# A change to a kernel

A Trainium2 kernel in raw Bass. Each change is traced through the code before it is run; then its result is given, and at the end why.

## The inputs

The reference program's inputs, by name, type and shape:

~~~text
x: float32 [8, 512, 512]
ctx_2048: float32 [8, 64, 512]
mask_BxS2_ik0: int32 [8, 64]
g_xattn: float32 [1]
g_ffn: float32 [1]
L0_xattn_Wq: float32 [512, 512]
L0_xattn_bq: float32 [512]
L0_xattn_Wk: float32 [512, 512]
L0_xattn_bk: float32 [512]
L0_xattn_Wv: float32 [512, 512]
L0_xattn_bv: float32 [512]
L0_xattn_Wo: float32 [512, 512]
L0_xattn_bo: float32 [512]
L0_xattn_ln_gamma: float32 [512]
L0_xattn_ln_beta: float32 [512]
L0_xattn_residual_scale: float32 []
L0_ffn_gate_w: float32 [2048, 512]
L0_ffn_gate_b: float32 [2048]
L0_ffn_val_w: float32 [2048, 512]
L0_ffn_val_b: float32 [2048]
L0_ffn_out_w: float32 [512, 2048]
L0_ffn_out_b: float32 [512]
~~~

## The kernel

This version passes the check below. Parts that the changes do not touch are left out, as marked.

~~~python
import math
from contextlib import ExitStack
import concourse.bass as bass
from concourse import mybir
F32 = mybir.dt.float32
F16 = mybir.dt.float16
BF16 = mybir.dt.bfloat16
I32 = mybir.dt.int32
ALU = mybir.AluOpType
ACT = mybir.ActivationFunctionType
AX = mybir.AxisListType.X
P = 128
# ... lines 13 to 19 left out
HALF = 1536.0
# ... lines 21 to 26 left out
ROUND = 12582912.0 + 0x6600
class Signal:
    def __init__(self, sem, per, first=0):
        self.sem, self.per, self.first = sem, per, first
    def count(self, row, n):
        return (row - self.first) * self.per + n
def build(nc, x, ctx_in, mask, g_x, g_f, Wq, bq, Wk, bk, Wv, bv, Wo, bo, ln_g, ln_b, res_scale,
          gate_w, gate_b, val_w, val_b, out_w, out_b, out):
    B, S, D = x.shape
    T = ctx_in.shape[1]
    F = gate_w.shape[0]
    NH = 16
    HD = D // NH
    KC = D // P
    FC = F // P
    NT = S // P
    CW = 512
    NCH = F // CW
# ... lines 45 to 50 left out
    with es:
        es.enter_context(nc.allow_non_contiguous_dma(reason="small tables"))
        def sb(name, shape, dt=F32):
            return es.enter_context(nc.sbuf_tensor(name, shape, dt))
        def sem(name):
            return es.enter_context(nc.semaphore(name))
        def per_row(name, per, first=0):
            return Signal(sem(name), per, first)
# ... lines 59 to 74 left out
        k_cut = area(3).bitcast(F16).rearrange("p (two n) -> p two n", two=2)
# ... lines 76 to 81 left out
        q_parts = room(6).bitcast(F16).rearrange("p (j s) -> p j s", j=NPAIR)
        def high_low(n):
            both = room(n).bitcast(F16).rearrange("p (two k s) -> p two k s", two=2, k=KC)
# ... lines 85 to 87 left out
        cT_both, hT_both = (room(n).bitcast(F16).rearrange("p (k s) -> p k s", k=2 * KC) for n in (7, 8))
# ... lines 89 to 91 left out
        xq32 = room(11)[:, 0:D]
        c_tok = room(11)[:, 2 * D:].rearrange("p (t d) -> p t d", t=2)
        q_whole = c_tok
        hidT = [r.bitcast(F16).rearrange("p (k n) -> p k n", k=FC) for r in (room(2)[:, 0:2 * D], room(3)[:, 2 * D:])]
        hid16 = room(2)[:, 2 * D:].bitcast(F16)
# ... lines 97 to 104 left out
        wq_hi, wq_lo, wo_hi, wo_lo = (sb(n, [P, KC, D], F16) for n in ("wq_hi", "wq_lo", "wo_hi", "wo_lo"))
# ... lines 106 to 109 left out
        unused_abs = valb_b[:, :].bitcast(F16)
        x0 = [xa[:, 0, :], xa[:, 1, :], room(4)[:, 0:D], room(4)[:, D:2 * D]]
        row_max_at = sb("row_max", [1, 5])
        unused_abs_out_w = room(4)[:, 0:2 * D].bitcast(F16)
# ... lines 114 to 126 left out
        kcur = sb("kcur", [P, 2 * NPAIR, 2 * T], F16)
        vcur = sb("vcur", [P, NPAIR, 2 * HD + 2])
        den_inv = sb("den_inv", [P, NT, NH])
        delta = sb("delta", [P, D])
# ... lines 131 to 136 stand in the diff
        ones = sb("ones", [P, P])
        bq_c = sb("bq_c", [P, KC])
# ... lines 139 to 163 left out
        round_c = sb("round_c", [P, 3])
# ... lines 165 to 173 left out
        xscale = sb("xscale", [P, NT])
# ... lines 175 to 180 left out
        psum = es.enter_context(nc.psum_tensor("psum", [P, 8 * CW], F32))
        bank = [psum[:, i * CW:(i + 1) * CW] for i in range(8)]
        psG, psV, psA = bank[0:2], bank[2:4], bank[4:6]
        psT, psO = bank[6], bank[7]
        psPV = psum[:, 4 * CW:6 * CW].rearrange("p (j n) -> p j n", j=NPAIR)
        psPV_first = [psum[:, i * CW:(i + 2) * CW].rearrange("p (j n) -> p j n", j=NPAIR) for i in (0, 2)]
        def half(b):
            return b[:, :].bitcast(F16)
        row_bank, all_max = psT[0:1, P:2 * P], psT[:, 0:5]
        def first_c_bank(t):
            return psA[1] if t % 2 else psT
        def low(ap):
            return ap.bitcast(F16).rearrange("p (n two) -> p n two", two=2)[:, :, 0]
# ... lines 194 to 225 left out
        s_met_sp, s_met_dve, s_met_pool = (sem(f"{e}_waits_met") for e in ("sync", "vector", "pool"))
# ... lines 227 to 273 left out
        xs_ready = per_row("x_scales", NT)
        iv_ready = per_row("inverse_scales", NT)
        iv_part = per_row("inverse_scale_part", NT * PARTS)
# ... lines 277 to 284 stand in the diff
        vb_ready = per_row("val_biased", NT * BIASED_BY_VECTOR)
        hid_ready = per_row("hidden_ready", NT * NCH)
# ... lines 287 to 295 left out
        iT_ready = per_row("inverse_rows_ready", NT)
# ... lines 297 to 303 left out
        def wait(eng, signal, row, n):
            value = signal.count(row, n)
            if isinstance(value, int) and value <= 0:
                return
            eng.wait_ge(signal.sem, value)
        def wait_alone(eng, met, signal, row, n):
            wait(eng, signal, row, n)
            eng.sem_inc(met, 1)
# ... lines 312 to 325 left out
        def ahead(row, t, n):
            return row + (t + n) // NT, (t + n) % NT
# ... lines 328 to 336 left out
        SETUP_BANKS = 4
        IN_TURN = [(name, k) for name in ("wk", "wv", "ctx", "keys", "values", "wq", "wo") for k in range(KC)]
# ... lines 339 to 344 left out
        def _(sp):
# ... lines 346 to 354 left out
            def normed_x(row, t):
                last, u = ahead(row, t, -2)
                wait_alone(sp, s_met_sp, lo_ready, last, u + 1)
                sp.dma_start(xa[:, t % 2, :], x[row, t * P:(t + 1) * P, :]).then_inc(xa_loaded[t % 2].sem, 16)
            def load_keys(row):
                if row is not FIRST + 1:
                    wait_alone(sp, s_met_sp, sc_done, row - 1, NPAIR)
# ... lines 362 to 368 left out
            def residual_x(row, t):
                last, u = ahead(row, t, -2)
                wait_alone(sp, s_met_sp, x1_ready, last, u + 1)
                sp.dma_start(xres[:, t % 2, :], x[row, t * P:(t + 1) * P, :]).then_inc(xt_loaded[t % 2].sem, 16)
            def hidden_T(row, t):
                last, u = ahead(row, t, -2)
                wait_alone(sp, s_met_sp, o_done, last, u + 1)
                for h in range(2):
                    wait_alone(sp, s_met_sp, h16_ready, row, 2 * t + h + 1)
                    sp.dma_start_transpose(hidT[t % 2][:, h * FC // 2:(h + 1) * FC // 2, :],
                                           hid16[:, h * F // 2:(h + 1) * F // 2]).then_inc(hidT_loaded.sem, 16)
            def h_T(row, t):
                if t == 0:
# ... lines 382 to 387 stand in the diff
                wait_alone(sp, s_met_sp, cl_ready, row, t + 1)
# ... lines 389 to 396 left out
            def body(b, prev, ffn, att, pre):
                a, c = b + 1, b + 2
                if b is FIRST:
# ... lines 400 to 408 left out
                    sp.wait_ge(s_wtr, 4)
# ... lines 410 to 415 stand in the diff
                    h_T(1, 3)
# ... lines 417 to 423 left out
                for t in range(NT):
                    if pre and t == 0 and (prev or not ffn):
                        for u in range(2):
                            normed_x(c, u)
                    if t < 2 and ffn:
                        residual_x(b, t + 2)
                    if t >= 2 and att:
                        residual_x(a, t - 2)
                    if t == 0 and att:
# ... lines 433 to 436 left out
                        wait_alone(sp, s_met_sp, pv_done, a - 1, NT)
# ... lines 438 to 441 left out
                    if prev if t == 0 else ffn:
                        hidden_T(*ahead(b, t, -1))
                    if pre and t in (1, 2):
# ... lines 445 to 455 stand in the diff
                wait_alone(sp, s_met_sp, y_ready, b, t + 1)
# ... lines 457 to 516 left out
        def _(pool):
# ... lines 518 to 524 left out
            G.tensor_copy(eye16[:], eye[:]).then_inc(s_eye, 1)
# ... lines 526 to 544 left out
            def update_start(row, t):
                if row is FIRST + 1 and t == 0:
                    pool.wait_ge(s_tanh, 2)
                wait(pool, xt_loaded[t % 2], row, 16 * (t // 2 + 1))
                G.tensor_tensor(xres[:, t % 2, :], xres[:, t % 2, :], beta_b[:], ALU.add).then_inc(xres_ready.sem, 1)
# ... lines 550 to 556 stand in the diff
                whole, left = inv[:, 0, :], inv[:, 1, :]
                parts = inv_cols[:, t % 2, 0:2 * PARTS * PARTS].rearrange("p (g i j) -> p g i j", g=2, j=PARTS)
# ... lines 559 to 569 left out
            def update_resid(row, t):
# ... lines 571 to 573 left out
                G.tensor_tensor(resid[:, t, :], x1, outb_b[:], ALU.add).then_inc(res_ready.sem, 1)
            def result(row, t):
                wait(pool, ys_ready, row, t + 1)
                G.tensor_tensor(resid[:, t, :], resid[:, t, :], y_part[:, t % 2, :], ALU.add).then_inc(y_ready.sem, 1)
# ... lines 578 to 585 left out
            def body(b, prev, ffn, att, pre):
# ... lines 587 to 602 left out
                if att:
# ... lines 604 to 606 left out
                for t in range(NT):
                    update = att if t == NT - 1 else ffn
                    if update:
                        update_start(*ahead(b, t, 1))
                    if pre:
                        ln1_root(c, t)
                    if prev if t < 2 else ffn:
                        result(*ahead(b, t, -2))
# ... lines 615 to 660 left out
        def _(act):
            A = nc.scalar
            def sum_abs(n, c):
# ... lines 664 to 666 left out
                A.activation(unused_abs_out_w if n == 2 else unused_abs, raw_w[n][c], ACT.Abs,
                             accum_out=wsum[:, n, c:c + 1]).then_inc(s_wabs, 1)
            def round_w(n, c):
                act.wait_ge(s_wrec, n + 1)
                A.activation(raw_w[n][c], raw_w[n][c], ACT.Identity, scale=wrec[:, n:n + 1],
                             bias=round_c[:, 0:1]).then_inc(s_wround, 1)
            def weight_copy(n, g):
                act.wait_ge(s_wtr, W_GROUPS * n + g + 1)
                A.activation(weight_T(n, g), half(gate_val_w_bank(n, g)).rearrange("p (k n) -> p k n", k=2), ACT.Identity,
                             bias=round_c[:, 1:2]).then_inc(s_wcopy, 1)
            def norm(row, t):
                wait(act, sh1, row, t + 1)
                tile = x0[t] if row is FIRST + 1 else xa[:, t % 2, :]
                A.activation(tile, tile, ACT.Identity, scale=rstd[:, 0, t:t + 1],
                             bias=shift1[:, t:t + 1]).then_inc(h_ready.sem, 1)
            def first_h_high(t):
                act.wait_ge(s_h0_tr, t + 1)
                A.copy(hT_hi[:, :, t * P:(t + 1) * P],
                       psA[t % 2].rearrange("p (k n) -> p k n", k=KC)).then_inc(s_h0_hi, 1)
            def h_high(row, t):
# ... lines 687 to 695 left out
                A.copy(both16[t % 2][:, 0:D], xa[:, t % 2, :]).then_inc(hi_ready.sem, 1)
            def body(b, prev, ffn, att, pre):
                a, c = b + 1, b + 2
                def silu(t, n):
                    if ffn and not prev and (t, n) == (1, 0):
                        act.wait_ge(s_wtr, 2 * W_GROUPS + 2)
                    wait(act, g_done, b, NCH * t + n + 1)
                    A.activation(gs[:, t % 2, n * CW:(n + 1) * CW], psG[n % 2], ACT.Silu,
                                 scale=dequant[:, t, 0:1]).then_inc(silu_done.sem, 1)
                def quant(row, t):
                    wait(act, hs_ready, row, t + 1)
                    for h in range(2):
# ... lines 708 to 721 stand in the diff
                    older, u = ahead(row, t, -2)
                    wait(act, y_ready, older, u + 1)
                    A.activation(y_part[:, t % 2, :], psO, ACT.Identity,
                                 scale=oscale[:, t:t + 1]).then_inc(ys_ready.sem, 1)
                def hidden_codes(row, t, h):
                    cols = slice(h * F // 2, (h + 1) * F // 2)
                    if h == 0:
                        last, u = ahead(row, t, -1)
                        wait(act, hidT_loaded, last, 16 * 2 * (u + 1))
                    if ffn and not prev and (t, h) == (0, 0):
                        act.wait_ge(s_wtr, 2 * W_GROUPS + 4)
                    wait(act, hq_ready, row, 2 * t + h + 1)
                    A.activation(hid16[:, cols], gs[:, t % 2, cols], ACT.Identity,
                                 bias=round_c[:, 2:3]).then_inc(h16_ready.sem, 1)
                def query(m):
# ... lines 737 to 747 left out
                    A.activation(whole, psA[(m + 1) % 2][:], ACT.Identity, scale=down_q[:, 0:1],
                                 bias=bq_c[:, m:m + 1]).then_inc(qT_ready.sem, 1)
                    wait(act, qT_ready, a, m + 1)
                    A.copy(q_parts[0:P // 2, 2 * m, :], whole[0:P // 2, :])
                    A.copy(q_parts[P // 2:, 2 * m + 1, :], whole[P // 2:, :]).then_inc(qh_ready.sem, 1)
                def exps(js):
                    for j in js:
# ... lines 755 to 757 left out
                        A.activation(probs[:, j, :], psA[(j + 1) % 2][:], ACT.Exp, scale=scur[:, 0:1],
                                     bias=scur[:, 1:2]).then_inc(p_ready.sem, 1)
                def c_high(t):
                    if b is FIRST:
                        act.wait_ge(s_c0_tr, t + 1)
                        A.copy(cT_hi[:, :, t * P:(t + 1) * P],
# ... lines 764 to 767 left out
                    elif pre:
# ... lines 769 to 772 left out
                    A.copy(both16[t % 2][:, 0:D], c_tok[:, t % 2, :]).then_inc(ch_ready.sem, 1)
                def first_row():
# ... lines 775 to 792 left out
                    c_high(3)
# ... lines 794 to 800 stand in the diff
                    h_high(1, 2)
# ... lines 802 to 820 left out
                for t in range(NT):
                    last = ahead(b, t, -1)
                    down = prev if t == 0 else ffn
# ... lines 824 to 839 stand in the diff
                            round_w(2, n - 1)
                        if ffn and not prev and (t, n) == (1, 0):
                            round_w(2, W_CHUNKS - 1)
                        if att and t == 2 and n:
                            c_high(n - 1)
                        if down and n in (CODES_AT, CODES_AT + 1):
                            hidden_codes(*last, n - CODES_AT)
                        if pre and n == 1:
                            norm(c, t)
# ... lines 849 to 860 stand in the diff
                        inverse_rows(*ahead(b, t, 1))
                    if att and t == 2:
                        c_high(NT - 1)
                    if ffn and not prev and t == 0:
                        round_w(2, 2)
                    result_first = attend or not att
                    end = ffn and not att and t == NT - 1
                    if ffn and not result_first:
                        quant(b, t)
                    if down and not end:
                        result(*last)
                    if ffn and result_first and not end:
                        quant(b, t)
            def copy(name, k, dst):
                act.wait_ge(s_pe, TURN[name, k] + 1)
                A.copy(dst[:, k, :], turn_bank(name, k)).then_inc(s_free_act, 1)
            def high(name, n, k, hi):
                act.wait_ge(s_up, n + 1)
                act.wait_ge(s_pe, TURN[name, k] + 1)
                A.activation(hi[:, k, :], turn_bank(name, k), ACT.Identity, scale=up[:, n:n + 1]).then_inc(s_hi, 1)
            def keys(m):
                act.wait_ge(s_pe, TURN["keys", m] + 1)
                A.activation(kv_raw[:, (m // 2 + 1) % 2, m % 2 * D:(m % 2 + 1) * D], turn_bank("keys", m),
                             ACT.Identity, bias=bk_c[:, m:m + 1]).then_inc(s_kraw, 1)
# ... lines 885 to 906 left out
            A.activation(tanh_x[:], gates[:, 0:1], ACT.Tanh)
            A.activation(tanh_f[:], gates[:, 1:2], ACT.Tanh).then_inc(s_tanh, 1)
            def values(r):
                act.wait_ge(s_pe, TURN["values", r] + 1)
                A.copy(v_raw[r // 2][:, r % 2 * D:(r % 2 + 1) * D], turn_bank("values", r)).then_inc(s_free_act, 1)
# ... lines 912 to 917 left out
            A.activation(gamma_b[:], gamma_b[:], ACT.Identity, scale=tanh_x[:, 0:1])
            A.activation(beta_b[:], beta_b[:], ACT.Identity, scale=tanh_x[:, 0:1])
            A.activation(outb_b[:], outb_b[:], ACT.Identity, scale=tanh_f[:, 0:1]).then_inc(s_tanh, 1)
            act.wait_ge(s_up, 4)
            A.activation(k_cut[:, 0, :], kT_all, ACT.Identity, scale=up[:, 3:4]).then_inc(s_khi, 1)
# ... lines 923 to 930 left out
            for q in (2, 3):
                cols = slice(q * QUARTER, (q + 1) * QUARTER)
                A.activation(last_hidden[:, cols], last_hidden[:, cols], ACT.Identity, scale=hscale[:, NT - 1:NT],
                             bias=round_c[:, 0:1]).then_inc(s_end_q[1], 1)
            for q in (2, 3):
                act.wait_ge(s_end_tr[1], q - 1)
                A.activation(hidT[(NT - 1) % 2][:, q * KC:(q + 1) * KC, :].rearrange("p k n -> p (k n)"),
                             half(bank[q])[:, 0:QUARTER], ACT.Identity,
                             bias=round_c[:, 1:2]).then_inc(s_end_T[1], 1)
        @block.vector
        def _(dve):
# ... lines 942 to 952 left out
            def weight_sum(n):
                dve.wait_ge(s_wabs, W_CHUNKS * (n + 1))
                V.tensor_reduce(wsum1[:, n:n + 1], wsum[:, n, :], AX, ALU.add).then_inc(s_wsum, 1)
# ... lines 956 to 973 left out
            def weight_copy(n, g):
# ... lines 975 to 985 left out
                V.tensor_scalar(dst, src, -HALF, None, ALU.add).then_inc(s_wcopy_v, 1)
# ... lines 987 to 996 left out
            def x_stats_var(row, t):
                wait(dve, ag1, row, t + 1)
                V.tensor_scalar(var_e[:, 0, t:t + 1], mv[:, t, 0, 1:2], EPS, None, ALU.add).then_inc(ve1.sem, 1)
# ... lines 1000 to 1019 left out
            def body(b, prev, ffn, att, pre):
                a, c = b + 1, b + 2
                def hidden(t, n):
                    part = gs[:, t % 2, n * CW:(n + 1) * CW]
                    wait(dve, v_done, b, NCH * t + n + 1)
                    if n < BIASED_BY_VECTOR:
                        if not prev and (t, n) == (0, 0):
                            dve.wait_ge(s_vbias, 16)
                        V.scalar_tensor_tensor(out=psV[n % 2], in0=psV[n % 2], scalar=dequant[:, t, 1:2],
                                               in1=valb_b[:, n * CW:(n + 1) * CW],
                                               op0=ALU.mult, op1=ALU.add).then_inc(vb_ready.sem, 1)
                        wait(dve, vb_ready, b, BIASED_BY_VECTOR * t + n + 1)
                        wait(dve, silu_done, b, NCH * t + n + 1)
                        V.tensor_tensor(part, psV[n % 2], part, ALU.mult).then_inc(hid_ready.sem, 1)
                        return
                    wait(dve, silu_done, b, NCH * t + n + 1)
                    V.scalar_tensor_tensor(out=part, in0=psV[n % 2], scalar=dequant[:, t, 1:2], in1=part,
                                           op0=ALU.mult, op1=ALU.mult).then_inc(hid_ready.sem, 1)
                def hidden_max(t, h):
                    wait(dve, hid_ready, b, NCH * t + 2 * h + 2)
                    V.tensor_reduce(hmax[:, t, h:h + 1], gs[:, t % 2, h * F // 2:(h + 1) * F // 2], AX, ALU.max,
                                    apply_absolute_value=True).then_inc(hm_ready.sem, 1)
                def hidden_scale(t):
# ... lines 1043 to 1045 left out
                    wait(dve, hg_ready, b, t + 1)
                    V.reciprocal(hr[:, t:t + 1], hg[:, t:t + 1]).then_inc(hr_ready.sem, 1)
# ... lines 1048 to 1057 stand in the diff
                        wait(dve, wo_done, row, t + 1)
                        V.bn_stats(stats[:, t, 1, :], psA[0]).then_inc(ln_stat.sem, 1)
                    pre_last = pre and update and tx >= 2
                    pre = pre and not pre_last
                    if pre:
                        x_stats_start(c, tx)
                    if update:
                        wait_alone(dve, s_met_dve, ln_stat, row, n)
                        V.bn_aggr(mv[:, t, 1, :], stats[:, t, 1, :]).then_inc(ln_ag.sem, 1)
                    if pre:
                        x_stats_mean(c, tx)
                    if update:
                        wait(dve, ln_ag, row, n)
                        V.tensor_scalar(var_e[:, 1, t:t + 1], mv[:, t, 1, 1:2], rs_down2[:, 0:1], EPS, ALU.mult,
                                        ALU.add).then_inc(ln_ve.sem, 1)
                    if pre:
                        x_stats_var(c, tx)
                    if update:
                        last, u = ahead(row, t, -1)
                        wait(dve, res_ready, last, u + 1)
# ... lines 1078 to 1081 left out
                def new_x(row, t):
# ... lines 1083 to 1085 left out
                    V.scalar_tensor_tensor(out=x1, in0=delta[:], scalar=rstd[:, 1, t:t + 1], in1=xres[:, t % 2, :],
                                           op0=ALU.mult, op1=ALU.add).then_inc(x1_ready.sem, 1)
                def x1_stats(row, t):
# ... lines 1089 to 1094 left out
                    V.tensor_scalar(var_e[:, 2, t:t + 1], mv[:, t, 2, 1:2], EPS, None, ALU.add).then_inc(ln_ve.sem, 1)
                def input_scale(row, t):
                    last, u = ahead(row, t, -1)
                    wait(dve, xq_ready, last, u + 1)
                    V.tensor_scalar(x1c, x1, mv[:, t, 2, 0:1], None, ALU.subtract).then_inc(xc_ready.sem, 1)
                    wait(dve, xc_ready, row, t + 1)
                    V.tensor_reduce(xmax[:, t:t + 1], x1c, AX, ALU.max,
# ... lines 1102 to 1108 left out
                    if b is not FIRST:
                        V.tensor_scalar(dequant[:, t, :], deq[:, 0:2], xg[:, t:t + 1], None, ALU.mult)
# ... lines 1111 to 1116 stand in the diff
                    V.tensor_scalar(both, both, EXP_HI, EXP_LO, ALU.min, ALU.max).then_inc(p_clip.sem, 1)
                def attention_out(t):
                    sums = psPV_first[t % 2] if b is FIRST else psPV
                    wait(dve, pv_done, a, t + 1)
                    V.reciprocal(den_inv[:, t, :].rearrange("p (j e) -> p j e", e=2),
                                 sums[:, :, 2 * HD:2 * HD + 2]).then_inc(den_ready.sem, 1)
                    last, u = ahead(a, t, -2)
                    if b is FIRST and t >= 2:
                        dve.wait_ge(s_c0_tr, t - 1)
                    elif b is FIRST + 1 and t < 2:
                        dve.wait_ge(s_c0_tr, t + 3)
                    else:
                        wait(dve, cl_ready, last, u + 1)
                    wait(dve, den_ready, a, t + 1)
                    V.tensor_tensor(c_tok[:, t % 2, :].rearrange("p (j e d) -> p j e d", e=2, d=HD),
                                    sums[:, :, 0:2 * HD].rearrange("p j (e d) -> p j e d", e=2),
                                    den_inv[:, t, :].rearrange("p (j e a) -> p j e a", e=2, a=1)
                                    .to_broadcast([P, NPAIR, 2, HD]), ALU.mult).then_inc(c_ready.sem, 1)
# ... lines 1135 to 1139 left out
                def first_row():
# ... lines 1141 to 1153 left out
                    attention_out(0)
                    attention_out(1)
                    first_c_low(0)
                    attention_out(2)
                    attention_out(3)
# ... lines 1159 to 1162 left out
                    new_x(0, 0)
                    x1_stats(0, 0)
# ... lines 1165 to 1170 stand in the diff
                    V.tensor_scalar(dequant[:, 0, :], deq[:, 0:2], xg[:, 0:1], None, ALU.mult).then_inc(s_const, 1)
                    x_stats(1, 3)
                    weight_copy(0, 1)
                    weight_copy(0, 3)
# ... lines 1175 to 1181 stand in the diff
                    weight_copy(0, 7)
                    weight_clip(1, 1)
# ... lines 1184 to 1189 left out
                out_w_now = ffn and not prev
                for t in range(NT):
                    nxt, last = ahead(b, t, 1), ahead(b, t, -1)
                    update = att if t == NT - 1 else ffn
                    down = prev if t == 0 else ffn
                    if out_w_now and t == 0:
                        x_stats(c, t)
                    else:
                        statistics(update, pre, *nxt, t)
                    for n in range(NCH):
# ... lines 1200 to 1210 stand in the diff
                        if out_w_now and t == 0 and n > 1:
                            if n == 3:
# ... lines 1213 to 1219 left out
                        if n == 0:
                            if update:
                                new_x(*nxt)
                            if pre:
# ... lines 1224 to 1227 left out
                        if n == 1:
                            if update:
# ... lines 1230 to 1246 stand in the diff
                        hidden_scale(t)
# ... lines 1248 to 1255 stand in the diff
                        q_low(a, KC - 1)
                    if att and t == 1:
# ... lines 1258 to 1279 left out
            def clean(y, src, one):
                V.tensor_scalar(y, src, FMAX, LIM, ALU.is_gt, ALU.mult)
                then(V.tensor_scalar(one, src, -FMAX, -LIM, ALU.is_lt, ALU.mult))
                then(V.tensor_tensor(y, y, one, ALU.add))
# ... lines 1284 to 1368 left out
            for q in (0, 1):
                cols = slice(q * QUARTER, (q + 1) * QUARTER)
                V.tensor_scalar(last_hidden[:, cols], last_hidden[:, cols], hscale[:, NT - 1:NT], ROUND, ALU.mult,
                                ALU.add).then_inc(s_end_q[0], 1)
            for q in (0, 1):
                dve.wait_ge(s_end_tr[0], q + 1)
                V.tensor_scalar(hidT[(NT - 1) % 2][:, q * KC:(q + 1) * KC, :].rearrange("p k n -> p (k n)"),
                                half(bank[q])[:, 0:QUARTER], -HALF, None, ALU.add).then_inc(s_end_T[0], 1)
            for i, (t, cols) in enumerate(END_PIECES):
# ... lines 1378 to 1382 left out
                V.scalar_tensor_tensor(out=resid[:, t, cols], in0=(psO if t == NT - 2 else psA[0])[:, cols],
                                       scalar=oscale[:, t:t + 1], in1=resid[:, t, cols], op0=ALU.mult,
                                       op1=ALU.add).then_inc(s_end_y, 1)
        @block.tensor
        def _(pe):
            M = nc.tensor
            def weight_total(n):
                pe.wait_ge(s_wsum, n + 1)
                M.matmul(psO[:, n:n + 1], ones[:], wsum1[:, n:n + 1], start=True, stop=True).then_inc(s_wtot, 1)
            def largest_in_a_row(n):
# ... lines 1393 to 1395 left out
                M.transpose(row_bank, amax1[:, n:n + 1], eye[:]).then_inc(s_amaxT, 1)
            def largest_to_all(n):
                pe.wait_ge(s_rmax, n + 1)
                M.matmul(all_max[:, n:n + 1], ones[0:1, :], row_max_at[:, n:n + 1], start=True,
                         stop=True).then_inc(s_amax, 1)
            def weight_transpose(n, g):
# ... lines 1402 to 1414 left out
                for i in range(8):
                    if n < 2:
                        k, r = 2 * (g % 2) + i // KC, i % KC
                        src = low(raw_w[n][g // 2])[:, r * D + k * P:r * D + (k + 1) * P]
                    else:
                        k, r = 8 * (g % 2) + i, g // 2
                        src = low(raw_w[n][r])[:, k * P:(k + 1) * P]
                    ins = M.transpose(half(ps)[:, i * P:(i + 1) * P], src, eye16[:])
                ins.then_inc(s_wtr, 1)
            def first_h_transpose(t):
# ... lines 1425 to 1427 left out
                for k in range(KC):
                    ins = M.transpose(psA[t % 2][:, k * P:(k + 1) * P], x0[t][:, k * P:(k + 1) * P], eye[:])
                ins.then_inc(s_h0_tr, 1)
            bo = bo_parts[:]
            def body(b, prev, ffn, att, pre):
                a, c = b + 1, b + 2
                def gate_val(t, i):
# ... lines 1435 to 1442 stand in the diff
                        for h in range(2):
                            pe.wait_ge(*copied(0, 2 * i + h))
                        pe.wait_ge(*copied(1, max(2 * i + 1, i + 2)))
                    for g, ps, w, done, used in ((0, psG[i % 2], wg, g_done, silu_done),
                                                 (1, psV[i % 2], wv, v_done, hid_ready)):
                        if m > 2:
                            wait(pe, used, b, m - 2)
                        for k in range(KC):
                            biased = g == 0 or i >= BIASED_BY_VECTOR
# ... lines 1452 to 1469 stand in the diff
                        wait(pe, ys_ready, last, u + 1)
                        wait(pe, hidT_loaded, row, 16 * 2 * (t + 1))
                    for k in chunks:
                        ins = M.matmul(psO[:], hidT[t % 2][:, k, :], wo2[:, k, :], start=(k == 0), stop=(k == FC - 1))
                    if FC - 1 in chunks:
                        ins.then_inc(o_done.sem, 1)
                def products(ps, pairs):
                    for n, (lhsT, rhs) in enumerate(pairs):
                        if b is FIRST and rhs is bo:
                            pe.wait_ge(s_bo, 16 * PARTS)
                        ins = M.matmul(ps[:], lhsT, rhs, start=(n == 0), stop=(n == len(pairs) - 1))
                    return ins
                def query(m):
# ... lines 1483 to 1485 left out
                    elif m == 0:
                        if ffn and not prev:
# ... lines 1488 to 1498 left out
                def scores(j):
# ... lines 1500 to 1507 left out
                    M.matmul(psA[(j + 1) % 2][:], kcur[:, j, :], q_parts[:, j, :], start=True, stop=False)
                    M.matmul(psA[(j + 1) % 2][:], kcur[:, NPAIR + j, :], q_parts[:, j, :],
                             start=False, stop=True).then_inc(sc_done.sem, 1)
                def weighted(t):
# ... lines 1512 to 1522 left out
                    for j in range(NPAIR):
                        for e in range(2):
                            half_rows = slice(e * T, (e + 1) * T)
                            ins = M.matmul(sums[half_rows, j, 0:2 * HD + 2],
# ... lines 1527 to 1529 left out
                def first_c_transpose(t):
# ... lines 1531 to 1533 left out
                    for k in range(KC):
                        ins = M.transpose(first_c_bank(t)[:, k * P:(k + 1) * P], c_tok[:, t % 2, k * P:(k + 1) * P],
# ... lines 1536 to 1546 left out
                def first_row():
# ... lines 1548 to 1566 left out
                        weight_transpose(0, g)
# ... lines 1568 to 1574 stand in the diff
                        weight_transpose(1, g)
                if b is FIRST:
                    first_row()
                    return
                out_w_now = ffn and not prev
                for t in range(NT):
                    nxt, last = ahead(b, t, 1), ahead(b, t, -1)
                    update = att if t == NT - 1 else ffn
                    finish = prev if t == 0 else ffn
                    attend = att and t == 2
                    if update:
                        if t == 1 and att:
# ... lines 1587 to 1589 left out
                        if not (t == 2 and att) and not (out_w_now and t == 0):
                            project(*nxt)
                    for i in range(NCH):
                        if ffn:
# ... lines 1594 to 1598 left out
                        if att and t == 0:
                            query(i)
                        if out_w_now and t == 0 and i == NCH - 1:
# ... lines 1602 to 1609 left out
                    if att and t == 1:
                        if out_w_now:
                            pe.wait_ge(*copied(2, W_GROUPS - 1))
                        for j in range(NPAIR):
                            scores(j)
                            if finish and j in BETWEEN_SCORES:
                                down(*last, BETWEEN_SCORES[j])
# ... lines 1617 to 1628 stand in the diff
            pe.wait_ge(s_eye, 3)
            n_pe = [0]
            def product(what, write):
                n = n_pe[0]
                assert IN_TURN[n] == what
                if n >= SETUP_BANKS:
                    used = IN_TURN[n - SETUP_BANKS]
                    if used in BY_SCALAR:
                        pe.wait_ge(s_free_act, BY_SCALAR[used] + 1)
                    elif used in BY_VECTOR:
                        pe.wait_ge(s_free_dve, BY_VECTOR[used] + 1)
                    else:
                        pe.wait_ge(s_kraw, used[1] + 1)
                write(bank[n % SETUP_BANKS]).then_inc(s_pe, 1)
                n_pe[0] += 1
            def transposed(src, k):
                def write(ps):
                    for r in range(KC):
                        ins = M.transpose(ps[:, r * P:(r + 1) * P], blocks(src)[:, r, k * P:(k + 1) * P], eye[:])
# ... lines 1648 to 1653 left out
            def projected(lhsT, rhs):
                def write(ps):
                    for k in range(KC):
                        ins = M.matmul(ps[:], lhsT(k), rhs(k), start=(k == 0), stop=(k == KC - 1))
# ... lines 1658 to 1661 left out
            def values(r):
                if r == 0:
                    pe.wait_ge(s_qkb, 16 * 3)
                def write(ps):
                    for k in range(KC):
                        M.matmul(ps[:], ctxT_all[:, k, r * P:(r + 1) * P], wvT[:, k, :], start=(k == 0), stop=False)
                    return M.matmul(ps[:], ones[0:1, :], delta[0:1, :], start=False, stop=True)
# ... lines 1669 to 1697 left out
            last_hidden = low(gs[:, (NT - 1) % 2, :])
            for q in (0, 2, 1, 3):
                pe.wait_ge(s_end_q[q // 2], q % 2 + 1)
                for k in range(KC):
                    at = q * QUARTER + k * P
                    ins = M.transpose(half(bank[q])[:, k * P:(k + 1) * P], last_hidden[:, at:at + P], eye16[:])
                ins.then_inc(s_end_tr[q // 2], 1)
            for q in (0, 2, 1, 3):
                pe.wait_ge(s_end_T[q // 2], q % 2 + 1)
                for k in range(q * KC, (q + 1) * KC):
                    ins = M.matmul(psA[0][:], hidT[(NT - 1) % 2][:, k, :], wo2[:, k, :], start=(k == 0),
# ... lines 1709 to 1713 left out
CODES_AT = 0
FIRST = -1
# ... lines 1716 to 1721 stand in the diff
_INS = ['x', 'ctx_2048', 'mask_BxS2_ik0', 'g_xattn', 'g_ffn', 'L0_xattn_Wq', 'L0_xattn_bq', 'L0_xattn_Wk',
        'L0_xattn_bk', 'L0_xattn_Wv', 'L0_xattn_bv', 'L0_xattn_Wo', 'L0_xattn_bo', 'L0_xattn_ln_gamma',
# ... lines 1724 to 1739 left out
~~~

## The check

Each version is built for the chip and then run in the instruction-level simulator with its race detector on. The run must end, and the outputs must be finite and agree with the reference within bounds. A version can fail by a data race, a semaphore race, a deadlock, NaN or inf, wrong values, a read of memory that it has not written, or a refusal by the build. The simulator fills memory that was never written with NaN and refuses most reads of bytes that still belong to an earlier tile.

## Change 1, to the kernel above

~~~diff
--- before.py
+++ after.py
@@ -131,6 +131,7 @@
         x1_both = sb("x1_both", [P, 2 * D])
         x1, x1c = delta[:], x1_both[:, D:]
         both16 = [r.bitcast(F16) for r in (room(11)[:, D:2 * D], x1_both[:, 0:D])]
+        xq16 = sb("xq16", [P, D], F16)
         xqT = sb("xqT", [P, 2, KC, P], F16)
         eye = sb("eye", [P, P])
         eye16 = sb("eye16", [P, P], F16)
@@ -277,8 +278,9 @@
         iv_left = per_row("inverse_scale_left", NT * (PARTS - 1))
         xq_ready = per_row("x_rounded", NT)
         res_ready = per_row("resid_ready", NT)
-        xq_tr = per_row("xq_transposed", NT)
-        xqT_ready = per_row("xqT_ready", NT)
+        xc16_ready = per_row("x_codes_ready", NT)
+        iv_tr = per_row("inverse_transposed", NT)
+        xqT_loaded = per_row("xqT_loaded", 16 * NT)
         g_done = per_row("gate_product", NT * NCH)
         v_done = per_row("val_product", NT * NCH)
         silu_done = per_row("silu_done", NT * NCH)
@@ -382,6 +384,11 @@
                     wait_alone(sp, s_met_sp, q_done, row - 1, KC)
                 wait_alone(sp, s_met_sp, lo_ready, row, t + 1)
                 sp.dma_start_transpose(hT_both[:, :, t * P:(t + 1) * P], both16[t % 2]).then_inc(hT_loaded[t % 2].sem, 16)
+            def x_T(row, t):
+                last, u = ahead(row, t, -2)
+                wait_alone(sp, s_met_sp, v_done, last, NCH * (u + 1))
+                wait_alone(sp, s_met_sp, xc16_ready, row, t + 1)
+                sp.dma_start_transpose(xqT[:, t % 2, :, :], xq16[:, :]).then_inc(xqT_loaded.sem, 16)
             def c_T(row, t):
                 if t == 0:
                     wait_alone(sp, s_met_sp, wo_done, row - 1, NT)
@@ -410,6 +417,7 @@
                     load_w(2, 0)
                     sp.wait_ge(s_wabs, 2 * W_CHUNKS)
                     sp.dma_start(valb_b[:, :], bcast(val_b[0:F // 2], F // 2)).then_inc(s_vbias, 16)
+                    x_T(0, 0)
                     sp.wait_ge(s_wtr, 6)
                     load_w(2, 1)
                     h_T(1, 2)
@@ -445,11 +453,17 @@
                         normed_x(c, t + 1)
                     if prev if t < 2 else ffn:
                         store(*ahead(b, t, -2))
+                    update = att if t == NT - 1 else ffn
+                    if update and not (att and t == 2) and not (pre and t == 3):
+                        x_T(*ahead(b, t, 1))
                     if att and t == 2:
                         for u in range(NT):
+                            if u == C_T_AHEAD and update:
+                                x_T(*ahead(b, t, 1))
                             c_T(a, u)
                     if pre and t == 3:
                         h_T(c, 2)
+                        x_T(*ahead(b, t, 1))
                     if pre and t != 2:
                         h_T(c, t)
             def store(b, t):
@@ -550,7 +564,7 @@
                 root(row, t, 0)
             def update_inverse(row, t):
                 last, u = ahead(row, t, -2)
-                wait_alone(pool, s_met_pool, xq_tr, last, u + 1)
+                wait_alone(pool, s_met_pool, iv_tr, last, u + 1)
                 wait_alone(pool, s_met_pool, xr_ready, row, t + 1)
                 if row is FIRST + 1 and t == 0:
                     pool.wait_ge(s_const, 3)
@@ -708,14 +722,17 @@
                         cols = slice(h * F // 2, (h + 1) * F // 2)
                         A.activation(gs[:, t % 2, cols], gs[:, t % 2, cols], ACT.Identity,
                                      scale=hscale[:, t:t + 1], bias=round_c[:, 0:1]).then_inc(hq_ready.sem, 1)
-                def round_input(row, t):
+                def input_codes(row, t):
                     last, u = ahead(row, t, -1)
-                    wait(act, xq_tr, last, u + 1)
+                    wait(act, xc16_ready, last, u + 1)
                     wait(act, xs_ready, row, t + 1)
                     A.activation(xq32, x1c, ACT.Identity, scale=xscale[:, t:t + 1],
                                  bias=round_c[:, 0:1]).then_inc(xq_ready.sem, 1)
+                    wait(act, xqT_loaded, last, 16 * (u + 1))
+                    wait(act, xq_ready, row, t + 1)
+                    A.activation(xq16[:, :], xq32, ACT.Identity, bias=round_c[:, 2:3]).then_inc(xc16_ready.sem, 1)
                 def inverse_rows(row, t):
-                    wait(act, xqT_ready, row, t + 1)
+                    wait(act, iv_tr, row, t + 1)
                     A.copy(inv_rows[:, t % 2, :], psT[:, 2 * P:3 * P]).then_inc(iT_ready.sem, 1)
                 def result(row, t):
                     wait(act, o_done, row, t + 1)
@@ -794,7 +811,6 @@
                     weight_copy(0, 0)
                     weight_copy(0, 2)
                     sum_abs(1, 3)
-                    round_input(0, 0)
                     round_w(0, 2)
                     norm(1, 2)
                     norm(1, 3)
@@ -824,16 +840,14 @@
                     attend = att and t == 2
                     update = att if t == NT - 1 else ffn
                     for n in range(NCH):
-                        if n == NCH - 1 and t == 0 and update:
-                            round_input(*ahead(b, t, 1))
                         if ffn:
                             silu(t, n)
                         if ffn and not prev and (t, n) == (0, 0):
                             sum_abs(2, W_CHUNKS - 1)
                         if pre and (t, n) == (3, 0):
                             h_high(c, 2)
-                        if n == NCH - 1 and t > 1 and update:
-                            round_input(*ahead(b, t, 1))
+                        if ffn and att and t == 2 and n == 3:
+                            input_codes(b, 3)
                         if att and t == 0:
                             query(n)
                         if ffn and not prev and t == 0 and n in (1, 2):
@@ -849,12 +863,8 @@
                     if att and t == 1:
                         wait(act, mask_set, a, 1)
                         exps(range(2))
-                        if update:
-                            round_input(*ahead(b, t, 1))
                         exps(range(2, NPAIR - 2))
                         exps(range(NPAIR - 2, NPAIR))
-                    if update and t == 1 and not att:
-                        round_input(*ahead(b, t, 1))
                     if pre and t != 2:
                         h_high(c, t)
                     if update:
@@ -1048,10 +1058,6 @@
                     V.tensor_scalar(oscale[:, t:t + 1], hg[:, t:t + 1], deq[:, 2:3], None, ALU.mult)
                     wait(dve, hr_ready, b, t + 1)
                     V.tensor_scalar(hscale[:, t:t + 1], hr[:, t:t + 1], QMAX, None, ALU.mult).then_inc(hs_ready.sem, 1)
-                def xq_T(row, t):
-                    wait(dve, xq_tr, row, t + 1)
-                    V.tensor_scalar(xqT[:, t % 2, :, :].rearrange("p k n -> p (k n)"), half(psT)[:, 0:D], -HALF, None,
-                                    ALU.add).then_inc(xqT_ready.sem, 1)
                 def statistics(update, pre, row, t, tx):
                     n = 2 * t + 1
                     if update:
@@ -1111,6 +1117,14 @@
                     wait(dve, xr_ready, row, t + 1)
                     V.tensor_scalar(xscale[:, t:t + 1], xr[:, t:t + 1], rstd[:, 2, t:t + 1], QMAX, ALU.mult,
                                     ALU.mult).then_inc(xs_ready.sem, 1)
+                def input_codes(row, t):
+                    last, u = ahead(row, t, -1)
+                    wait(dve, xc16_ready, last, u + 1)
+                    wait(dve, xs_ready, row, t + 1)
+                    V.tensor_scalar(xq32, x1c, xscale[:, t:t + 1], ROUND, ALU.mult, ALU.add).then_inc(xq_ready.sem, 1)
+                    wait(dve, xqT_loaded, last, 16 * (u + 1))
+                    wait(dve, xq_ready, row, t + 1)
+                    V.tensor_scalar(xq16[:, :], xq32, -ROUND, None, ALU.add).then_inc(xc16_ready.sem, 1)
                 def bound(i):
                     wait(dve, p_ready, a, 2 * i + 2)
                     both = probs[:, 2 * i:2 * i + 2, :]
@@ -1165,6 +1179,7 @@
                     first_c_low(2)
                     first_c_low(3)
                     input_scale(0, 0)
+                    input_codes(0, 0)
                     weight_sum(1)
                     x_stats(1, 2)
                     weight_scale(1)
@@ -1175,7 +1190,6 @@
                     x_shift(1, 2)
                     x_shift(1, 3)
                     weight_clip(0, 2)
-                    xq_T(0, 0)
                     weight_round(0, 3)
                     weight_clip(1, 0)
                     weight_copy(0, 5)
@@ -1200,11 +1214,13 @@
                         if out_w_now and t == 1 and n == 2:
                             weight_copy(2, 6)
                             weight_copy(2, 7)
+                        if att and t == 2 and n in (2,):
+                            attention_out(n)
                         if ffn:
                             hidden(t, n)
                         if out_w_now and t == 1 and n == 2:
                             hidden_max(t, 0)
-                        if att and t == 2:
+                        if att and t == 2 and n not in (2,):
                             attention_out(n)
                         if out_w_now and t == 0 and n == 1:
                             weight_scale(2)
@@ -1230,17 +1246,14 @@
                                 x1_stats(*nxt)
                             if update and not (att and t == 2):
                                 input_scale(*nxt)
+                                input_codes(*nxt)
                             if ffn and not (out_w_now and t == 1):
                                 hidden_max(t, 0)
                         if n == 2 and update and att and t == 2:
                             input_scale(*nxt)
                         if n == 3:
-                            if update and not att:
-                                xq_T(*nxt)
                             if ffn:
                                 hidden_max(t, 1)
-                            if update and att and t >= 2:
-                                xq_T(*nxt)
                         if att and t == 0 and n:
                             q_low(a, n - 1)
                     if ffn:
@@ -1248,8 +1261,6 @@
                     if att and t == 1:
                         for i in range(NPAIR // 4):
                             bound(i)
-                    if update and att and t < 2:
-                        xq_T(*nxt)
                     if out_w_now and t == 0:
                         weight_copy(2, 1)
                     if att and t == 0:
@@ -1435,8 +1446,7 @@
                     m = NCH * t + i + 1
                     cols = slice(i * CW, (i + 1) * CW)
                     if i == 0:
-                        wait(pe, xqT_ready, b, t + 1)
-                        wait(pe, iT_ready, b, t + 1)
+                        wait(pe, xqT_loaded, b, 16 * (t + 1))
                         if t == 0 and not prev:
                             pe.wait_ge(s_brow, 16 * 2 * PARTS)
                     if t == 0 and not prev:
@@ -1452,18 +1462,18 @@
                             ins = M.matmul(ps[:], xqT[:, t % 2, k, :], w[:, k, cols], start=(k == 0),
                                            stop=(k == KC - 1 and not biased))
                         if biased:
+                            if i == 0:
+                                wait(pe, iT_ready, b, t + 1)
                             at = (g * F // 2) + i * CW
                             ins = M.matmul(ps[:], inv_rows[:, t % 2, :], bias_parts[:, at:at + CW],
                                            start=False, stop=True)
                         ins.then_inc(done.sem, 1)
-                def xq_transpose(row, t):
-                    wait(pe, xq_ready, row, t + 1)
-                    codes = low(xq32)
-                    for k in range(KC):
-                        M.transpose(half(psT)[:, k * P:(k + 1) * P], codes[:, k * P:(k + 1) * P], eye16[:])
+                def inverse_transpose(row, t):
+                    last, u = ahead(row, t, -1)
+                    wait(pe, iT_ready, last, u + 1)
                     wait(pe, iv_part, row, PARTS * (t + 1))
                     M.matmul(psT[:, 2 * P:3 * P], inv_cols[:, t % 2, :], eye_b16[:],
-                             start=True, stop=True).then_inc(xq_tr.sem, 1)
+                             start=True, stop=True).then_inc(iv_tr.sem, 1)
                 def down(row, t, chunks):
                     if 0 in chunks:
                         last, u = ahead(row, t, -1)
@@ -1568,7 +1578,7 @@
                     wait(pe, d_ready, 0, 1)
                     project(0, 1)
                     weight_total(1)
-                    xq_transpose(0, 0)
+                    inverse_transpose(0, 0)
                     for g in range(SETUP_BANKS, W_GROUPS):
                         weight_transpose(0, g)
                     for g in range(W_GROUPS):
@@ -1617,12 +1627,12 @@
                     before = AFTER_SCORES if att and t == 1 else FC if t == NT - 1 else FC // 2
                     if finish and not (att and t == 1):
                         down(*last, range(before))
-                    if update:
-                        xq_transpose(*nxt)
                     if out_w_now and t == 0:
                         weight_transpose(2, 1)
                     if finish and before < FC:
                         down(*last, range(before, FC))
+                    if update:
+                        inverse_transpose(*nxt)
                     if att and t == 1 and ffn:
                         wait(pe, p_ready, a, NPAIR)
                         project(*ahead(b, t, 2))
@@ -1716,6 +1726,7 @@
 W_CHUNKS = 4
 W_GROUPS = 8
 BIASED_BY_VECTOR = 2
+C_T_AHEAD = 2
 BETWEEN_SCORES = {1: range(0, 5), 2: range(5, 6), 3: range(6, 9), 4: range(9, 10), 5: range(10, 11), 6: range(11, 12)}
 AFTER_SCORES = 12
 OUT_W_EARLY = 2
~~~

### Trace

1. Hunks in order.
 - `xq16`: a new SBUF tensor [P, D] fp16. D is 512 (`psA` viewed as KC x 128 in a 512-column bank), so it takes 1024 bytes per partition.
 - Semaphores: `xq_tr` and `xqT_ready` go; `xc16_ready`, `iv_tr` and `xqT_loaded` (16·NT per row) arrive.
 - SP: new `x_T`, called in the first row, once per tile in the body, and between `c_T` calls at u == 2.
 - Pool: `update_inverse` waits on `iv_tr`.
 - ACT: `round_input` becomes `input_codes`, called only for (b, 3) at t == 2, n == 3; `inverse_rows` waits on `iv_tr`.
 - DVE: `xq_T` is removed, `input_codes` added; `attention_out(2)` moves ahead of `hidden(2, 2)`.
 - PE: `gate_val` waits on `xqT_loaded`, with `iT_ready` moved to the bias matmul; `xq_transpose` becomes `inverse_transpose`, issued after all of `down`.

2. Names. Every printed use of `xq_tr`, `xqT_ready`, `round_input`, `xq_transpose` and `xq_T` is replaced. The space total cannot be formed, because room sizes are left out; growth is 1 KiB.

3. Is each tile coded exactly once? DVE codes (0,0) in `first_row`. In the body it runs at n == 1 under `if update and not (att and t == 2)`. With att and ffn at t == 2, `nxt` is (b,3), and ACT covers it under `if ffn and att and t == 2 and n == 3`. Without att, t == 2 falls back to DVE. At t == 3 `update` is att, giving (a,0). On SP, the general condition excludes `att and t == 2` (handled at `C_T_AHEAD`) and `pre and t == 3` (handled after `h_T(c, 2)`). One `x_T` per tile results, provided pre implies att.

4. Are values unchanged? The old path took the low half of `x*scale + ROUND`, which reads as fp16 1536 + code, transposed it and added `-HALF`. The new path adds `-ROUND`: 12582912 + 26112 = 12609024, below 2^24, so it is exact in fp32 and the code fits fp16. ACT uses `round_c[:, 2:3]` just as `hidden_codes` does before its transpose. Its initialisation is left out, but the passing hidden path uses it to turn rounded values into codes. DVE rounds multiply and add separately, while the Trainium skill describes ACT's affine as one fused rounding; only near-ties can move, by one code.

5. Is the transpose legal? `xqT[:, t % 2, :, :]` is [128, 4, 128] from [128, 512] in fp16, issued on SP. `hidden_T` has the same form, [128, 8, 128] from [128, 1024], and `lhsT` `xqT[:, t % 2, k, :]` expects that layout. The DMA page wants 2-byte data, an SBUF destination, HWDGE and one transposing stream; every printed transpose is on SP.

6. Can `xqT_loaded` be met by the wrong DMA? Increments of 16 from two transposes in flight could mix. `x_T(t+1)` waits for `xc16_ready` of t+1; that writer first waits `xqT_loaded, last, 16 * (u + 1)`. For tile 3: 48 must have landed before ACT writes `xq16`. So one DMA at a time is in flight, and each full multiple of 16 names one transfer. The same wait protects `xq16` from overwrite.

7. Can `xq_ready` and `xc16_ready`, now raised by two engines, race? ACT's tile 3 starts after `xc16_ready` = 3, which follows DVE's `xq_ready` = 3. DVE's (a,0) waits `xc16_ready` = 4. The two writers alternate in a chain. `xq32` is rewritten only after `xc16_ready` of the last tile, and `x1c` after `xq_ready` in `input_scale`. The same-engine read of `xq32` has its own `xq_ready` wait on both engines.

8. Overwrite of `xqT[t % 2]`: `x_T` waits `v_done, last, NCH * (u + 1)`. For (b,3) that is 8, the final val matmul of tile 1. The tensor engine completes matmuls in program order, so the gate reads are also over. For (0,0) and (0,1) the count is non-positive and nothing has read the slot.

9. Inverse path. `inverse_transpose` waits `iT_ready` of the previous tile, so ACT has read `psT[:, 2P:3P]`; that closes the bank conflict. Pool's rewrite of `inv_cols[t % 2]` waits `iv_tr` of t-2. Is `inv_rows[(t+1) % 2]` still read when ACT copies? `iv_tr` for t+1 is issued after `gate_val(t)`, hence after `gate_val(t-1)`, its last reader. `gate_val` reads `inv_rows` first at i == 0, g == 0, where `biased` is true and the moved wait stands.

10. Waits lost with `xq_T`. ACT's `silu(0,0)` reads `dequant[:, 0, 0:1]`, which DVE now writes after `input_codes(0, 0)`. Does anything order them? `gate_val(0, 0)` also waits `copied(0, 0)` and `copied(0, 1)`; DVE's `weight_copy(0, 1)` follows that dequant write. It also needs `iT_ready`, behind Pool's `wait_ge(s_const, 3)`. For later tiles, `dequant` precedes the `xscale` write that raises `xs_ready`, which `input_codes` waits on. Ordered.

11. First row, deadlock question. SP stands at `x_T(0, 0)` before `load_w(2, 1)`. DVE reaches `input_codes(0, 0)` from `input_scale`; its wait counts for row -1 are skipped, so it needs nothing SP issues later. PE's `inverse_transpose(0, 0)` needs `iv_part`, Pool needs `s_const` 3, and the last printed increment follows `weight_scale(1)`, whose `weight_total(1)` PE issued earlier.

12. Middle trip, t == 1 with att. PE does scores and `down(b,0)`, then `inverse_transpose(b,2)`; ACT's `inverse_rows(b,2)` follows `exps`, then `quant`, then `result(b,0)`. `down(b,0)` needs `hidden_T(b,0)`, fed by ACT at n 0 and 1, and `ys_ready` of the previous tile, raised at t == 0. No return edge.

13. t == 2 with att. SP: `c_T(a,0)`, `c_T(a,1)`, then `x_T(b,3)`. `cl_ready` 2 comes through `c_high(1)`, ACT n == 2, before ACT's `input_codes` at n == 3. `c_high(2)` comes after it and wants at most `both16[0]` back from `c_T(a,0)`, already ahead of `x_T`. ACT waits `xs_ready` from DVE n == 2. DVE's early `attention_out(2)` needs `cl_ready` 1 and `pv_done` 3; PE's `gate_val(2, 3)` needs only `hid_ready` of chunk 1, so withholding `hidden(2, 2)` blocks nothing before that. The chain runs forward only.

14. t == 3: `h_T(c, 2)` precedes `x_T(a, 0)`, fed by DVE n == 1; `h_T(c, 3)` follows. On the last row neither update nor pre applies, so no orphan wait remains.

15. `weight_transpose(2, 1)` now precedes `inverse_transpose(0, 1)`. Its bank choice is left out. Printed lines show psT used in the body only for the inverse, so no conflict can be shown.

16. Weighing. No printed fault stands. The riskiest new access is the DMA transpose from the single-buffered `xq16`, closed by `wait(dve, xqT_loaded, last, 16 * (u + 1))` and its ACT twin. Space and the hidden bank map remain small doubts. The forecast is that the version passes.

Verdict before the run: it passes the check (chance of passing: 77 in 100).

### Result

The version failed with a data race.

~~~text
PsumBankConflict: PSUM bank conflict (core 0): PE WRITE(psum) and the earlier Activation READ(psum) both use PSUM bank 0, partitions 0-31, and nothing orders them: the earlier instruction is Activation instruction #173 and engine PE is only synchronized with Activation instructions through #171.
Prior Instruction I-1749 : ACT Activation wait:S[gate_product]>=15 out=[dt.float32@arena_set+3072:[[24576, 128], [1, 512]]] in=[dt.float32@psum_set:[[4096, 128], [1, 512]], 0, dt.float32@dequant_set+6:[[8, 128], [1, 1]], 0] func=ActivationFunctionType.Silu  update:S[silu_done]++1
Current Instruction I-5146 :  PE Matmult wait:S[xqT_loaded]>=R[PE_tmp_5143] out=[dt.float32@psum_set:[[4096, 128], [1, 512]]] in=[dt.float16@ternary_set+8192:[[24576, 128], [1, 512]], dt.float16@xqT_set:[[1024, 128], [1, 128]]] start_tensor_calc=True stop_tensor_calc=False tile_size=(128, 128) tile_position=(0, 0) 
~~~

## Trying a fix

The message sets a start matmul into PSUM bank 0 (`psG[0]`), waiting on `xqT_loaded`, against an ACT `Silu` of the earlier row. Its `gate_product` 15 is NCH·3 + 2 + 1 and `dequant_set+6` is tile 3, so it is `silu(3, 2)`. The matmul is `gate_val(0, 0)` of the next row: m = 1, so `if m > 2` skips the wait on `used`. Before, `iT_ready` stood ahead of it, raised by ACT after tile 3's silus; the change moved it behind these matmuls. `psV` lost its cover too: `xq_T` followed `hidden(3, 3)` on DVE, whereas `input_codes` runs at n == 1. The repair must order both bank pairs across rows. Restoring `iT_ready`'s place would serve only `psG`; counting `used` for m = 1 and 2 serves all four.

~~~diff
--- before.py
+++ after.py
@@ -1456,6 +1456,5 @@
                     for g, ps, w, done, used in ((0, psG[i % 2], wg, g_done, silu_done),
                                                  (1, psV[i % 2], wv, v_done, hid_ready)):
-                        if m > 2:
-                            wait(pe, used, b, m - 2)
+                        wait(pe, used, b, m - 2)
                         for k in range(KC):
                             biased = g == 0 or i >= BIASED_BY_VECTOR
~~~

With NT·NCH = 16 increments a row, the first two chunks of row b now wait for 16b - 1 and 16b, exactly the last readers of their banks. For row 0 the counts are -1 and 0, which `wait` skips. The old waits implied the same events, so a new deadlock is unlikely. The remaining risks are another cross-row order lost with `xq_ready` or `xqT_ready`, perhaps in left-out lines, and a register-held count with a negative term. Chance of passing: 80 in 100.

The patched version passed the check.

The run confirms that row-crossing reuse waits remove the reported conflict without a deadlock or bad count; the patched version was not run on a chip. The patch cures the fault: it holds each write only for the last reader of its own bank, and every part of change 1 stays. It gives up only starting those writes before that read ends. That `psV` needed the wait is not proven, as no run tested it alone. The printed lines show no other place to mend.

## Why change 1 failed

A PSUM bank and quadrant may be rewritten only once its last reader on another engine has finished, even across rows. The rule comes from the message and the code; before the change, waits meant for other data protected these lines. The Trainium skill's PSUM page says a TensorE write meeting a ScalarE read in one bank and quadrant raises `PSUM_COLLISION` and mostly spoils the read, so on a chip results would be harmed when they overlap (not run).

The trace in hindsight. Step 9 stopped too early. It saw the moved wait and asked only whether `inv_rows` was still covered: "where `biased` is true and the moved wait stands". It assumed that `iT_ready` guarded nothing else. Step 10 listed the waits lost with `xq_T` but followed only `dequant`. The printed `if m > 2:` shows that chunks 0 and 1 of a row had no bank guard of their own, so the waits under `if i == 0:` carried it.

The val banks are a likely second race, which the failing run stopped too early to show; the patched version's `hid_ready` wait covers it.

Step 16's "No printed fault stands" is false for the same reason: the printed lines show the unguarded write to `psG[0]`.

To carry over. When a wait is moved later or replaced by one from another engine, list every buffer and PSUM bank that the waiting engine writes after the old place, and check that each one's last reader is still ordered before the write, particularly where a guard such as `if m > 2:` skips the bank's own wait at a row's start.
